# A change to a kernel

A Trainium2 kernel in Tile for eight cores. Each change is traced through the code before it is run; then its result is given, and at the end why.

## The inputs

From the reference program:

~~~python
kernel_name = 'mk_adj_resnorm_d4_adj_256_d4dc5c'
~~~

The reference program's inputs, by name, type and shape, before any split over the cores:

~~~text
x: bfloat16 [4096, 256]
adj: bfloat16 [4096, 4096]
L0_gnn_Wqkv: bfloat16 [256, 768]
L0_gnn_bqkv: bfloat16 [768]
L0_gnn_Wout: bfloat16 [256, 256]
L0_gnn_bout: bfloat16 [256]
L0_gnn_graph_bias: bfloat16 [1, 1, 1]
L1_gnn_W: bfloat16 [256, 256]
L1_gnn_a: bfloat16 [512]
L2_gnn_W: bfloat16 [256, 256]
L2_gnn_b: bfloat16 [256]
L3_gnn_W: bfloat16 [256, 256]
~~~

## The kernel

This version passes the check below. Parts that the changes do not touch are left out, as marked.

~~~python
from concourse import bass, mybir, masks
BF = mybir.dt.bfloat16
F32 = mybir.dt.float32
I32 = mybir.dt.int32
ALU = mybir.AluOpType
ACTF = mybir.ActivationFunctionType
AX = mybir.AxisListType
EPS = 1e-5
D_LO, D_HI = 1e-25, 1e30
AB_HI = 30.0
T = 4
R = 8
KV = 516
GROUP = [list(range(R))]
def input_shard_spec():
    rows = (("core_a", "core_b", "hbm"), None)
    return {"adj": rows, "x": rows}
def kernel(tc, ins, outs):
    nc = tc.nc
    pidv = nc.vector.partition_id()
    out = outs[0]
    with tc.sbuf_pool(name="keep", bufs=1) as keep, tc.sbuf_pool(name="work", bufs=2) as work:
        ET = mybir.EngineType
# ... lines 24 to 26 left out
        xo = keep.tile([128, T, 256], BF, name="xo")
        nc.sync.dma_start(out=xo[:], in_=ins["x"].rearrange("(t p) d -> p t d", p=128))
        wqkv = keep.tile([128, 2, 768], BF, name="wqkv")
        bqk = keep.tile([128, 4], BF, name="bqk")
        bvr = keep.tile([1, 256], BF, name="bvr")
        gb = keep.tile([128, 1], BF, name="gb")
        ident = keep.tile([128, 128], BF, name="ident")
        qblk = keep.tile([128, 2, T, 2, 128], BF, name="qblk")
        a12 = keep.tile([128, 2, 2], BF, name="a12")
        a12s = keep.tile([128, 4], BF, name="a12s")
        bias0 = keep.tile([128, 256], BF, name="bias0")
        bias2 = keep.tile([128, 256], BF, name="bias2")
        wout = keep.tile([128, 2, 256], BF, name="wout")
        w1 = keep.tile([128, 2, 260], BF, name="w1")
        w2n = keep.tile([128, 2, 256], BF, name="w2n")
        w3 = keep.tile([128, 2, 256], BF, name="w3")
        eps = keep.tile([128, 1], F32, name="eps")
        nc.vector.memset(eps[:], EPS)
        onesc = keep.tile([128, 1], BF, name="onesc")
        nc.vector.memset(onesc[:], 1.0)
        onesr = keep.tile([1, 128], BF, name="onesr")
        nc.vector.memset(onesr[:], 1.0)
        bqkf = keep.tile([128, 4], F32, name="bqkf")
        gbf = keep.tile([128, 1], F32, name="gbf")
        adjT = [keep.tile([128, R, 512], BF, name=f"adjT{t}") for t in range(T)]
        kvs_all = keep.tile([128, T, KV], BF, name="kvs")
        kvs = [kvs_all[:, t, :] for t in range(T)]
        kva = [keep.tile([128, R, KV], BF, name=f"kva{t}") for t in range(T)]
        s1 = [keep.tile([128, 259], BF, name=f"s1_{t}") for t in range(T)]
        e1 = [keep.tile([128, R, 260], BF, name=f"e1_{t}") for t in range(T)]
        s2 = [keep.tile([128, 258], BF, name=f"s2_{t}") for t in range(T)]
        s3 = [keep.tile([128, 256], BF, name=f"s3_{t}") for t in range(T)]
        s4 = [keep.tile([128, 256], BF, name=f"s4_{t}") for t in range(T)]
        cb = keep.tile([128, 512], F32, name="cb")
        eb = keep.tile([128, 512], BF, name="eb")
        xb = keep.tile([128, T, 256], F32, name="xb")
        xn = keep.tile([128, T, 256], BF, name="xn")
        x2p = keep.tile([128, T, 256], F32, name="x2p")
        deg = keep.tile([128, T], F32, name="deg")
        dinv = keep.tile([128, T], F32, name="dinv")
        dinv2 = keep.tile([128, T], F32, name="dinv2")
        av = keep.tile([128, T], F32, name="av")
        w2T = keep.tile([128, 2, 256], BF, name="w2T")
        wa1r = keep.tile([128, 2, 2, 128], BF, name="wa1r")
        bad = keep.tile([128, T], F32, name="bad")
        flag = keep.tile([1, 1], I32, name="flag")
        shared = [a[:] for g in (kva, e1) for a in g]
        adjq = ins["adj"].rearrange("(q p) c -> q p c", p=128)
        outv = out[:, :].rearrange("(r t p) f -> t p r f", r=R, p=128)
        def gather(dst, src, cc, k):
            dst = dst[:, :, 0:src.shape[-1]]
            inc = cc.remote_dma_broadcast_einops(dst, src[:], remote_sem=cc.sems[k], repeat="R p f -> S p R f")
            cc.wait_inc(cc.sems[k], inc, acquire=[dst])
        def rsqrt(o, i, bias):
            nc.scalar.activation(o, i, ACTF.Ln, bias=bias)
            nc.scalar.activation(o, o, ACTF.Exp, scale=-0.5)
        def ln_tiles():
            return work.tile([128, 6], F32, name="st"), work.tile([128, 2], F32, name="mv"), work.tile([128, 1], F32, name="rs")
        def layernorm(src_ap, dst):
            st, mv, rs = ln_tiles()
            nc.vector.bn_stats(out=st[:], in_=src_ap)
            nc.vector.bn_aggr(out=mv[:], in_=st[:])
            rsqrt(rs[:], mv[:, 1:2], eps[:])
            nc.vector.tensor_scalar(out=dst, in0=src_ap, scalar1=mv[:, 0:1], scalar2=rs[:], op0=ALU.subtract, op1=ALU.mult)
        def transposed_stages(psum, src_bf):
            tp = psum.tile([128, 2, 128], BF, name="xtp", tag="ep", bufs=1)
            for k in range(2):
                nc.tensor.transpose(tp[:, k, :], src_bf[:, k * 128:(k + 1) * 128], ident[:])
            yield
            xt = work.tile([128, 2, 128], BF, name="xt")
            nc.scalar.copy(xt[:], tp[:])
            return xt
        def transposed(psum, src_bf, tag="ep"):
            tp = psum.tile([128, 2, 128], BF, name="xtp", tag=tag, bufs=2 if tag == "tp" else 1)
            for k in range(2):
                nc.tensor.transpose(tp[:, k, :], src_bf[:, k * 128:(k + 1) * 128], ident[:])
            xt = work.tile([128, 2, 128], BF, name="xt")
            nc.scalar.copy(xt[:], tp[:])
            return xt
        def accumulators(psa):
            return [psa.tile([128, 512], F32, name="accs", tag=f"accs{q}", bufs=1) for q in range(T)]
        def l0_head(acc, t, slow):
            a4 = acc[:, 0:260].rearrange("p (h c) -> p h c", h=4)
            den = work.tile([128, 4], F32, name="den")
            rc = work.tile([128, 4], F32, name="rc")
            nc.vector.reciprocal(rc[:], a4[:, :, 64])
            nc.vector.tensor_copy(den[:], a4[:, :, 64])
            if not slow:
                nc.vector.tensor_copy(deg[:, t:t + 1], acc[:, 260:261])
            o = work.tile([128, 4, 64], BF, name="o")
            nc.vector.tensor_tensor(out=o[:], in0=a4[:, :, 0:64], in1=rc[:].unsqueeze(2).to_broadcast([128, 4, 64]), op=ALU.mult)
            return den, o
        late_flags = []
        def l0_epilogue(ps, den, o, t, slow, cc):
            ot = yield from transposed_stages(ps, o[:].rearrange("p h c -> p (h c)"))
            yield
            py = ps.tile([128, 256], F32, name="py", tag="ep", bufs=1)
            for k in range(2):
                nc.tensor.matmul(py[:], lhsT=ot[:, k, :], rhs=wout[:, k, :], start=(k == 0), stop=(k == 1))
            yield
            y = work.tile([128, 256], F32, name="y")
# ... lines 128 to 147 left out
            pw = ps.tile([128, 386], F32, name="pw", tag="ep", bufs=1)
            for k in range(2):
                nc.tensor.matmul(pw[:, 0:258], lhsT=x1T[:, k, :], rhs=w1[:, k, 0:258], start=(k == 0), stop=False, skip_group_check=True)
            for k in range(2):
                nc.tensor.matmul(pw[:, 256:258], lhsT=x1T[:, k, :], rhs=w1[:, k, 258:260], start=False, stop=(k == 1), skip_group_check=True)
            if not slow:
                for k in range(2):
# ... lines 155 to 166 left out
            else:
                B = work.tile([128, 1], F32, name="B")
# ... lines 169 to 173 left out
            nc.vector.tensor_tensor(out=s1[t][:, 258:259], in0=pw[:, 257:258], in1=s1[t][:, 257:258], op=ALU.subtract)
            gather(e1[t], s1[t], cc, 4 + t)
            if not slow:
                ok = work.tile([128, 6], F32, name="ok")
# ... lines 178 to 180 left out
                def flags():
                    nc.gpsimd.tensor_tensor(out=ok[:, 4:6], in0=ok[:, 4:6], in1=ok[:, 4:6], op=ALU.mult)
                    nc.gpsimd.tensor_scalar(out=ok[:, 4:6], in0=ok[:, 4:6], scalar1=AB_HI * AB_HI, scalar2=None, op0=ALU.is_lt)
                    hi = work.tile([128, 4], F32, name="hi")
                    nc.gpsimd.tensor_scalar(out=hi[:], in0=den[:], scalar1=D_HI, scalar2=None, op0=ALU.is_lt)
                    nc.gpsimd.tensor_scalar(out=ok[:, 0:4], in0=den[:], scalar1=D_LO, scalar2=None, op0=ALU.is_gt)
                    nc.gpsimd.tensor_tensor(out=ok[:, 0:4], in0=ok[:, 0:4], in1=hi[:], op=ALU.mult)
                    nc.gpsimd.tensor_tensor(out=ok[:, 0:2], in0=ok[:, 0:2], in1=ok[:, 2:4], op=ALU.mult)
                    nc.gpsimd.tensor_tensor(out=ok[:, 0:2], in0=ok[:, 0:2], in1=ok[:, 4:6], op=ALU.mult)
                    nc.gpsimd.tensor_tensor(out=ok[:, 0:1], in0=ok[:, 0:1], in1=ok[:, 1:2], op=ALU.mult)
                    nc.gpsimd.tensor_scalar(out=bad[:, t:t + 1], in0=ok[:, 0:1], scalar1=-1.0, scalar2=1.0, op0=ALU.mult, op1=ALU.add)
                if t >= 2:
                    late_flags.append(flags)
# ... lines 194 to 196 left out
        def l1_epilogue(ps, acc, t, cc, spaced=True):
            rc = work.tile([128, 1], F32, name="rc1")
            nc.vector.reciprocal(rc[:], acc[:, 256:257])
            y = work.tile([128, 256], F32, name="y")
# ... lines 201 to 214 left out
            pz = ps.tile([128, 256], F32, name="pz", tag=("acc", "ep")[t % 2], bufs=1)
# ... lines 216 to 218 left out
            nc.vector.tensor_scalar(out=s2[t][:, 0:256], in0=pz[:], scalar1=dinv2[:, t:t + 1], scalar2=None, op0=ALU.mult)
            nc.gpsimd.tensor_copy(s2[t][:, 256:258], bad[:, t:t + 1].to_broadcast([128, 2]))
            gather(kva[t], s2[t], cc, 8 + t)
            nc.gpsimd.tensor_tensor(out=x2p[:, t, :], in0=xn[:, t, :], in1=bias2[:], op=ALU.add)
            yield
        def l2_epilogue(ps, acc, t, cc):
            y = work.tile([128, 256], F32, name="y")
# ... lines 226 to 238 left out
            pz = ps.tile([128, 256], F32, name="pz", tag=("acc", "ep")[t % 2], bufs=1)
            for k in range(2):
                nc.tensor.matmul(pz[:], lhsT=x3T[:, k, :], rhs=w3[:, k, :], start=(k == 0), stop=(k == 1))
            nc.vector.tensor_scalar(out=s3[t][:], in0=pz[:], scalar1=dinv[:, t:t + 1], scalar2=None, op0=ALU.mult)
            gather(e1[t], s3[t], cc, 12 + t)
            yield
        def l3_epilogue(ps, acc, t, cc):
            hr = work.tile([128, 256], F32, name="hr")
            nc.scalar.activation(hr[:], acc[:, 0:256], ACTF.Relu, scale=dinv[:, t:t + 1])
            y = work.tile([128, 256], F32, name="y")
            nc.vector.tensor_tensor(out=y[:], in0=hr[:], in1=xn[:, t, :], op=ALU.add)
            layernorm(y[:], s4[t][:])
            gather(kva[t], s4[t], cc, 16 + t)
            nc.sync.dma_start(out=outv[t], in_=kva[t][:, :, 0:256])
            yield
        def propagate(ps, psa, src, epilogue, cc, active, advance, middle=None):
            acc = accumulators(psa)
            def part(t, q, last=False):
                for r in range(R):
                    nc.tensor.matmul(acc[q][:, 0:256], lhsT=adjT[t][:, r, q * 128:(q + 1) * 128], rhs=src[t][:, r, 0:256], start=(t == 0 and r == 0), stop=(t == T - 1 and r == R - 1))
                    if r % 4 == 3:
                        advance()
# ... lines 261 to 264 left out
            for q in range(T):
                if q >= 2:
                    part(1, q)
                for t in range(2, T):
                    part(t, q)
                active.append(epilogue(ps, acc[q], q, cc))
        def sum_flags(ps):
            pfl = ps.tile([1, R], F32, name="pfl", tag="ep", bufs=1)
            for t in range(T):
                nc.tensor.matmul(pfl[:], lhsT=onesc[:], rhs=kva[t][:, :, 256], start=(t == 0), stop=(t == T - 1))
            fl = work.tile([1, 1], F32, name="fl")
            nc.vector.tensor_reduce(out=fl[:], in_=pfl[:], op=ALU.add, axis=AX.X)
            nc.vector.tensor_copy(flag[:], fl[:])
        def tail_layers(ps, psa, cc, active, advance, middle=None):
            propagate(ps, psa, kva, l2_epilogue, cc, active, advance)
            propagate(ps, psa, e1, l3_epilogue, cc, active, advance, middle)
            while active:
                advance()
        def slow_path():
            with (tc.psum_pool(name="ps", bufs=2) as ps, tc.psum_pool(name="psa", bufs=1) as psa,
                  tc.sbuf_pool(name="slow", bufs=1) as sl,
                  tc.collective(replica_groups=GROUP, shared_outs=shared, sems=20) as cc):
                na = sl.tile([128, R, T, 128], BF, name="na")
                mk = sl.tile([128, R, T, 128], BF, name="mk")
                s = sl.tile([128, T, R, 128], F32, name="s")
                p = sl.tile([128, T, R, 128], BF, name="p")
                ones = sl.tile([128, 128], BF, name="ones")
                nc.vector.memset(ones[:], 1.0)
                def chunks():
                    for t in range(T):
                        for g in (0, 4):
                            yield t, g, s[:, t, g:g + 4, :], na[:, g:g + 4, t, :], mk[:, g:g + 4, t, :]
                def masked(sc, mc, big):
                    pen = sl.tile([128, 4, 128], F32, name="pen", bufs=2)
                    nc.vector.tensor_scalar(out=pen[:], in0=mc, scalar1=big, scalar2=-big, op0=ALU.mult, op1=ALU.add)
                    nc.vector.tensor_tensor(out=sc, in0=sc, in1=mc, op=ALU.mult)
                    nc.vector.tensor_tensor(out=sc, in0=sc, in1=pen[:], op=ALU.add)
                def softmax_sum(acc_ap, rhs):
                    m = sl.tile([128, 1], F32, name="m")
                    flat = s[:].rearrange("p t r c -> p (t r c)")
                    nc.vector.tensor_reduce(out=m[:], in_=flat, op=ALU.max, axis=AX.X)
                    nm = sl.tile([128, 1], F32, name="nm")
# ... lines 307 to 309 left out
                    for t in range(T):
                        tp = ps.tile([128, R, 128], BF, name="ptp", tag="tp")
                        for r in range(R):
                            nc.tensor.transpose(tp[:, r, :], p[:, t, r, :], ident[:])
                        pT = sl.tile([128, R, 128], BF, name="pT", bufs=2)
# ... lines 315 to 317 left out
                def drain(gen):
                    for _ in gen:
                        pass
                for t in range(T):
                    gather(kva[t], kvs[t], cc, t)
                for q in range(T):
                    nc.sync.dma_start(out=na[:].rearrange("p r t c -> p (r t c)"), in_=adjq[q])
                    nc.vector.tensor_scalar(out=mk[:], in0=na[:], scalar1=0.0, scalar2=None, op0=ALU.not_equal)
                    o4 = sl.tile([128, 260], F32, name="o4")
                    for hd in range(4):
                        pr, hh = hd // 2, hd % 2
                        for t, g, sc, nac, mc in chunks():
                            S = psa.tile([128, 4, 128], F32, name="Sq", tag="accs0")
                            for r in range(4):
                                nc.tensor.matmul(S[:, r, :], lhsT=qblk[:, pr, q, hh, :], rhs=kva[t][:, g + r, pr * 128:(pr + 1) * 128], start=True, stop=True, skip_group_check=True)
                            gba = sl.tile([128, 4, 128], F32, name="gba", bufs=2)
                            nc.vector.tensor_scalar(out=gba[:], in0=nac, scalar1=gbf[:], scalar2=None, op0=ALU.mult)
                            nc.vector.scalar_tensor_tensor(out=sc, in0=S[:], scalar=0.125, in1=gba[:], op0=ALU.mult, op1=ALU.add)
                            masked(sc, mc, 1e9)
                        acc = psa.tile([128, 512], F32, name="acch", tag="accs1")
                        softmax_sum(acc[:, 0:65], lambda t, r: kva[t][:, r, 256 + hd * 65:256 + (hd + 1) * 65])
                        nc.vector.tensor_copy(o4[:, hd * 65:(hd + 1) * 65], acc[:, 0:65])
                    den, o = l0_head(o4, q, True)
                    drain(l0_epilogue(ps, den, o, q, True, cc))
                bf = sl.tile([128, T, R, 2], F32, name="bf")
                for t in range(T):
                    nc.vector.tensor_copy(bf[:, t], e1[t][:, :, 257:259])
                for q in range(T):
                    nc.sync.dma_start(out=na[:].rearrange("p r t c -> p (r t c)"), in_=adjq[q])
                    nc.vector.tensor_scalar(out=mk[:], in0=na[:], scalar1=0.0, scalar2=None, op0=ALU.is_gt)
                    own = mk[:, bass.ds(pidv, 1), q, :]
                    nc.vector.tensor_tensor(out=own, in0=own, in1=ident[:].unsqueeze(1), op=ALU.max)
                    for t, g, sc, nac, mc in chunks():
                        S = psa.tile([128, 4, 128], F32, name="bq", tag="accs0")
                        for r in range(4):
                            for x in range(2):
                                dg = sl.tile([128, 128], BF, name="dg", bufs=2)
                                nc.vector.tensor_scalar(out=dg[:], in0=ident[:], scalar1=bf[:, t, g + r, x:x + 1], scalar2=None, op0=ALU.mult)
                                nc.tensor.matmul(S[:, r, :], lhsT=ones[:], rhs=dg[:], start=(x == 0), stop=(x == 1), skip_group_check=True)
                        z = sl.tile([128, 4, 128], F32, name="z", bufs=2)
# ... lines 358 to 360 left out
                    acc = psa.tile([128, 512], F32, name="acch", tag="accs1")
                    softmax_sum(acc[:, 0:257], lambda t, r: e1[t][:, r, 0:257])
                    h1 = sl.tile([128, 257], F32, name="h1", tag=f"h1_{q}")
                    nc.vector.tensor_copy(h1[:], acc[:, 0:257])
                    drain(l1_epilogue(ps, h1, q, cc))
                active = []
                def advance():
                    for a in list(active):
                        drain(a)
                        active.remove(a)
                tail_layers(ps, psa, cc, active, advance)
        with tc.psum_pool(name="ps", bufs=2) as ps, tc.collective(replica_groups=GROUP, shared_outs=shared, sems=21) as cc:
            psa_open = tc.psum_pool(name="psa", bufs=1, reuse_waits="tile")
            with tc.sbuf_pool(name="m0p", bufs=1) as m0p:
                m0 = [m0p.tile([128, R, 512], BF, name=f"m0_{t}") for t in range(T)]
                fac = {}
                bbs = {}
                def factors_sum(t):
                    bbs[t] = work.tile([128, R], F32, name="bb", tag=f"bb{t}", bufs=1)
                    nc.vector.tensor_tensor(out=bbs[t][:], in0=e1[t][:, :, 257], in1=e1[t][:, :, 258], op=ALU.add)
                def factors(t):
                    if t not in bbs:
                        factors_sum(t)
                    bb = bbs[t]
                    Ff = work.tile([128, R], F32, name="Ff", tag=f"Ff{t}", bufs=1)
                    nc.scalar.activation(Ff[:], bb[:], ACTF.Exp, scale=-0.8)
                    lf = work.tile([128, R], F32, name="lf", tag=f"lf{t}", bufs=1)
                    nc.vector.tensor_scalar(out=lf[:], in0=bb[:], scalar1=-0.8, scalar2=None, op0=ALU.mult)
                    fac[t] = (Ff, lf)
                with tc.sbuf_pool(name="l0", bufs=1) as l0, tc.psum_pool(name="pss", bufs=2) as pss:
                    anat = [l0.tile([128, R, T, 128], BF, name="anat", tag="anat", bufs=2) for q in range(T)]
                    def load_adj(eng, q):
                        eng.dma_start(out=anat[q][:].rearrange("p r t c -> p (r t c)"), in_=adjq[q])
                    wqkv_in = ins["L0_gnn_Wqkv"].rearrange("(k p) n -> p k n", p=128)
                    def load_wqkv(eng, c):
                        eng.dma_start(out=wqkv[:, :, c * 256:(c + 1) * 256], in_=wqkv_in[:, :, c * 256:(c + 1) * 256])
                    load_wqkv(nc.scalar, 1)
                    load_wqkv(nc.sync, 2)
                    load_wqkv(nc.sync, 0)
                    with nc.allow_non_contiguous_dma(reason="small vectors"):
                        nc.scalar.dma_start(out=bqk[:], in_=ins["L0_gnn_bqkv"][0:512].rearrange("(c p) -> p c", p=128))
                        nc.scalar.dma_start(out=bvr[:], in_=ins["L0_gnn_bqkv"][512:768].rearrange("(o n) -> o n", o=1))
                        nc.scalar.dma_start(out=gb[:], in_=ins["L0_gnn_graph_bias"].rearrange("a b c -> a (b c)").to_broadcast([128, 1]))
                    def load_first(eng, h):
                        eng.dma_start(out=anat[0][:, 4 * h:4 * h + 4].rearrange("p r t c -> p (r t c)"), in_=adjq[0][:, 2048 * h:2048 * h + 2048])
                    load_first(nc.sync, 0)
                    masks.make_identity(nc, ident[:])
                    nc.vector.memset(kvs_all[:, :, 256:516].rearrange("p t (h c) -> p t h c", h=4)[:, :, :, 64:65], 1.0)
                    wz = l0.tile([128, 512], BF, name="wz", tag="pe", bufs=3)
                    nc.vector.memset(wz[:], 0.0)
                    nc.vector.memset(qblk[:], 0.0)
                    wps = ps.tile([128, 512], F32, name="wps", tag="ep", bufs=1)
                    for _ in range(5):
                        nc.tensor.matmul(wps[:], lhsT=wz[:, 0:128], rhs=wz[:], start=True, stop=True)
                    xoT = l0.tile([128, 2, 512], BF, name="xoT")
                    tp = ps.tile([128, 2, 128], BF, name="tp0", tag="tp")
# ... lines 417 to 419 left out
                    def rest_transposed():
                        for k in range(2):
                            tp = ps.tile([128, 3, 128], BF, name="tpr", tag="tp")
                            for t in range(1, T):
                                nc.tensor.transpose(tp[:, t - 1, :], xo[:, t, k * 128:(k + 1) * 128], ident[:])
                            (nc.vector.tensor_copy if k == 0 else nc.scalar.copy)(xoT[:, k, 128:512], tp[:].rearrange("p t c -> p (t c)"))
                    nc.vector.tensor_copy(bqkf[:], bqk[:])
                    steps = [(q, t) for q in range(T) for t in range(T)]
                    items = [(q, t, r) for (q, t) in steps for r in range(0, R, 2)]
                    tps, ees, nzs, mms, Ss, pes, pms, accs = {}, {}, {}, {}, {}, {}, {}, {}
                    PE_BIAS = (6,)
                    def b_transpose(n):
                        if n < len(steps):
                            q, t = steps[n]
                            tps[n] = ps.tile([128, R, 128], BF, name="tpa", tag="tp")
                            for r in range(R):
                                nc.tensor.transpose(tps[n][:, r, :], anat[q][:, r, t, :], ident[:])
                    def b_copy(n):
                        if n < len(steps):
                            q, t = steps[n]
                            nc.vector.tensor_copy(adjT[t][:, :, q * 128:(q + 1) * 128], tps[n][:])
                    def b_exp(n):
                        if n < len(steps):
                            ees[n] = l0.tile([128, 6, 128], BF, name="ee", bufs=2)
                            nc.scalar.activation(ees[n][:, 0:6, :], tps[n][:, 0:6, :], ACTF.Exp, scale=gbf[:])
                    def b_nonzero(n):
                        if n < len(steps):
                            q, t = steps[n]
                            nzs[n] = l0.tile([128, R, 128], BF, name="nz", bufs=2)
                            nc.vector.tensor_scalar(out=nzs[n][:], in0=adjT[t][:, :, q * 128:(q + 1) * 128], scalar1=0.0, scalar2=None, op0=ALU.not_equal)
                    def b_mask(n):
                        if n < len(steps):
                            mms[n] = l0.tile([128, 6, 128], BF, name="mm", bufs=2)
                            nc.vector.tensor_tensor(out=mms[n][:, 0:6, :], in0=ees.pop(n)[:, 0:6, :], in1=nzs[n][:, 0:6, :], op=ALU.mult)
                    def b_mask1(n):
                        q, t = steps[n]
                        qc = slice(q * 128, (q + 1) * 128)
                        nc.gpsimd.tensor_scalar(out=m0[t][:, :, qc], in0=adjT[t][:, :, qc], scalar1=0.0, scalar2=None, op0=ALU.is_gt)
                    def own_mask1(n):
                        q, t = steps[n]
                        if t == q:
                            own = m0[t][:, bass.ds(pidv, 1), q * 128:(q + 1) * 128]
                            nc.vector.tensor_tensor(out=own, in0=own, in1=ident[:].unsqueeze(1), op=ALU.max)
                    def scores(n):
                        if n < len(items):
                            q, t, r = items[n]
                            Ss[n] = pss.tile([128, 4, 2, 128], F32, name="S", tag="S", bufs=2)
                            if r in PE_BIAS:
                                for i in range(2):
                                    for hh in range(2):
                                        nc.tensor.matmul(Ss[n][:, 2 * hh:2 * hh + 2, i, :], lhsT=anat[q][:, r + i, t, :], rhs=gbi[:], start=(i == 0), stop=False, skip_group_check=True)
                            for i in range(2):
                                for pr in range(2):
                                    for hh in range(2):
                                        pp = slice(hh * 64, hh * 64 + 64)
                                        nc.tensor.matmul(Ss[n][:, 2 * hh + pr, i, :], lhsT=kva[t][pp, r + i, pr * 128:(pr + 1) * 128], rhs=qblk[pp, pr, q, hh, :], start=(r not in PE_BIAS), stop=True, skip_group_check=True)
                    def expo(n):
                        pes[n] = l0.tile([128, 4, 2, 128], BF, name="pe", tag="pe", bufs=3)
                        nc.scalar.activation(pes[n][:], Ss.pop(n)[:], ACTF.Exp, scale=0.125)
                    def mask(n):
                        q, t, r = items[n]
                        pms[n] = l0.tile([128, 4, 2, 128], BF, name="pm", bufs=4)
                        nc.vector.tensor_tensor(out=pms[n][:], in0=pes.pop(n)[:], in1=(nzs if r in PE_BIAS else mms)[n // 4][:, r:r + 2, :].unsqueeze(1).to_broadcast([128, 4, 2, 128]), op=ALU.mult)
                    def values(n):
                        q, t, r = items[n]
                        if t == 0 and r == 0:
                            accs[q] = ps.tile([128, 261], F32, name="acc", tag="acc", bufs=1)
                        acc, pm = accs[q], pms.pop(n)
                        for i in range(2):
                            first, last = (t == 0 and r + i == 0), (t == T - 1 and r + i == R - 1)
                            for hd in range(4):
                                nc.tensor.matmul(acc[:, hd * 65:(hd + 1) * 65], lhsT=pm[:, 2 * (hd % 2) + hd // 2, i, :], rhs=kva[t][:, r + i, 256 + hd * 65:256 + (hd + 1) * 65], start=(first and hd == 0), stop=last, skip_group_check=True)
                            nc.tensor.matmul(acc[:, 260:261], lhsT=adjT[t][:, r + i, q * 128:(q + 1) * 128], rhs=onesc[:], start=False, stop=last, skip_group_check=True)
                    pk0 = pss.tile([128, 2, 128], F32, name="pk0", tag="S", bufs=2)
                    pkr = pss.tile([128, 2, 512], F32, name="pkr", tag="S", bufs=2)
                    def keys(dst, c0, c1):
                        for pr in range(2):
                            for k in range(2):
                                nc.tensor.matmul(dst[:, pr, 0:c1 - c0], lhsT=wqkv[:, k, 256 + pr * 128:256 + (pr + 1) * 128], rhs=xoT[:, k, c0:c1], start=(k == 0), stop=(k == 1), skip_group_check=True)
                    def key_bias(src, t0, t1):
                        for pr in range(2):
                            if pr and t0 == 0:
                                nc.scalar.activation(kvs_all[:, 0, 128:256], src[:, 1, :], ACTF.Identity, bias=bqkf[:, 3:4])
                                continue
                            nc.vector.tensor_scalar(out=kvs_all[:, t0:t1, pr * 128:(pr + 1) * 128], in0=src[:, pr, 0:(t1 - t0) * 128].rearrange("p (t c) -> p t c", t=t1 - t0), scalar1=bqkf[:, 2 + pr:3 + pr], scalar2=None, op0=ALU.add)
                    def own_v(t, tag):
                        pv = ps.tile([128, 256], F32, name="pv", tag=tag, bufs=1)
                        for k in range(2):
                            nc.tensor.matmul(pv[:], lhsT=xoT[:, k, t * 128:(t + 1) * 128], rhs=wqkv[:, k, 512:768], start=(k == 0), stop=False)
                        nc.tensor.matmul(pv[:], lhsT=onesr[:], rhs=bvr[:], start=False, stop=True)
                        v4 = kvs[t][:, 256:516].rearrange("p (h c) -> p h c", h=4)
                        nc.scalar.copy(v4[:, :, 0:64], pv[:].rearrange("p (h c) -> p h c", h=4))
                    def own_q(q0, q1):
                        n = (q1 - q0) * 128
                        for pr in range(2):
                            pq = ps.tile([128, q1 - q0, 128], F32, name="pq", tag="acc" if q0 + pr == 0 else "ep", bufs=1)
                            for k in range(2):
                                nc.tensor.matmul(pq[:], lhsT=wqkv[:, k, pr * 128:(pr + 1) * 128], rhs=xoT[:, k, q0 * 128:q1 * 128], start=(k == 0), stop=(k == 1))
                            yield
                            for hh in range(2):
                                pp = slice(hh * 64, hh * 64 + 64)
                                if pr == 0:
                                    nc.vector.tensor_scalar(out=qblk[pp, pr, q0:q1, hh, :], in0=pq[pp, :, :], scalar1=bqkf[pp, pr:pr + 1], scalar2=None, op0=ALU.add)
                                else:
                                    nc.scalar.activation(qblk[pp, pr, q0:q1, hh, :], pq[pp, :, :], ACTF.Identity, bias=bqkf[pp, pr:pr + 1])
                            yield
                            if pr == 0:
                                yield
                    keys(pk0, 0, 128)
                    key_bias(pk0, 0, 1)
                    gather(kva[0], kvs[0][:, 0:256], cc, 0)
                    load_first(nc.gpsimd, 1)
                    for _ in own_q(0, 1):
                        pass
                    rest_transposed()
                    own_v(0, "ep")
                    inc = cc.remote_dma_broadcast_einops(kva[0][:, :, 256:KV], kvs[0][:, 256:KV], remote_sem=cc.sems[20], repeat="R p f -> S p R f")
                    cc.wait_inc(cc.sems[20], inc, acquire=[kva[0][:, :, 256:KV]])
                    nc.vector.tensor_copy(gbf[:], gb[:])
                    gbi = l0.tile([128, 2, 128], BF, name="gbi")
                    for i in range(2):
                        nc.vector.tensor_scalar(out=gbi[:, i, :], in0=ident[:], scalar1=gbf[:], scalar2=8.0, op0=ALU.mult, op1=ALU.mult)
                    keys(pkr, 128, 512)
                    key_bias(pkr, 1, 4)
                    for t in range(1, T):
                        own_v(t, ("acc", "ep")[t % 2])
                        gather(kva[t], kvs[t], cc, t)
                    def first_step(h):
                        if h == 0:
                            tps[0] = ps.tile([128, R, 128], BF, name="tpa", tag="tp")
                            ees[0] = l0.tile([128, 6, 128], BF, name="ee", bufs=2)
                            nzs[0] = l0.tile([128, R, 128], BF, name="nz", bufs=2)
                            mms[0] = l0.tile([128, 6, 128], BF, name="mm", bufs=2)
                        a, b, c = 4 * h, 4 * h + 4, min(4 * h + 4, 6)
                        for r in range(a, b):
                            nc.tensor.transpose(tps[0][:, r, :], anat[0][:, r, 0, :], ident[:])
                        nc.scalar.activation(ees[0][:, a:c, :], tps[0][:, a:c, :], ACTF.Exp, scale=gbf[:])
                        nc.vector.tensor_copy(adjT[0][:, a:b, 0:128], tps[0][:, a:b, :])
                        nc.vector.tensor_scalar(out=nzs[0][:, a:b, :], in0=adjT[0][:, a:b, 0:128], scalar1=0.0, scalar2=None, op0=ALU.not_equal)
                        nc.vector.tensor_tensor(out=mms[0][:, a:c, :], in0=ees[0][:, a:c, :], in1=nzs[0][:, a:c, :], op=ALU.mult)
                    scores(0)
                    expo(0)
                    first_step(0)
                    load_adj(nc.gpsimd, 1)
                    with nc.allow_non_contiguous_dma(reason="small vectors"):
                        nc.gpsimd.dma_start(out=bias0[:], in_=ins["L0_gnn_bout"].rearrange("(o n) -> o n", o=1).to_broadcast([128, 256]))
                        nc.gpsimd.dma_start(out=bias2[:], in_=ins["L2_gnn_b"].rearrange("(o n) -> o n", o=1).to_broadcast([128, 256]))
                    nc.gpsimd.dma_start(out=w1[:, :, 0:256], in_=ins["L1_gnn_W"].rearrange("(k p) n -> p k n", p=128))
                    nc.gpsimd.dma_start(out=w2n[:], in_=ins["L2_gnn_W"].rearrange("(k p) n -> p k n", p=128))
                    with nc.allow_non_contiguous_dma(reason="small vector"):
                        nc.gpsimd.dma_start(out=a12s[:], in_=ins["L1_gnn_a"].rearrange("(c p) -> p c", p=128))
                    nc.gpsimd.dma_start(out=wout[:], in_=ins["L0_gnn_Wout"].rearrange("(k p) n -> p k n", p=128))
                    nc.gpsimd.dma_start(out=w3[:], in_=ins["L3_gnn_W"].rearrange("(k p) n -> p k n", p=128))
                    def later_weights():
                        yield from own_q(1, T)
                        for t in range(T):
                            nc.gpsimd.tensor_tensor(out=xb[:, t, :], in0=xo[:, t, :], in1=bias0[:], op=ALU.add)
                        nc.vector.tensor_copy(a12[:], a12s[:].rearrange("p (s k) -> p k s", s=2))
                        w1T = l0.tile([128, 2, 256], BF, name="w1T")
                        for (src, dst) in ((w1, w1T), (w2n, w2T)):
                            tp = ps.tile([128, 2, 256], BF, name="tpw", tag="ep", bufs=1)
                            for a in range(2):
                                for b in range(2):
                                    nc.tensor.transpose(tp[:, b, a * 128:(a + 1) * 128], src[:, a, b * 128:(b + 1) * 128], ident[:])
                            yield
                            nc.vector.tensor_copy(dst[:], tp[:])
                            yield
                            if src is w1:
                                yield
                        for k in range(2):
                            pa = ps.tile([128, 2], F32, name="pa", tag="ep", bufs=1)
                            for c in range(2):
                                nc.tensor.matmul(pa[:], lhsT=w1T[:, c, k * 128:(k + 1) * 128], rhs=a12[:, c, :], start=(c == 0), stop=(c == 1))
                            yield
                            nc.vector.tensor_copy(w1[:, k, 256:258], pa[:])
                            nc.vector.tensor_tensor(out=w1[:, k, 258:260], in0=pa[:], in1=w1[:, k, 256:258], op=ALU.subtract)
                            for x in range(2):
                                nc.vector.tensor_copy(wa1r[:, k, x, :], w1[:, k, 256 + 2 * x:257 + 2 * x].to_broadcast([128, 128]))
                            if k == 0:
                                yield
                    load_adj(nc.sync, 2)
                    load_adj(nc.sync, 3)
                    extra = None
                    def finish_values(m):
                        values(m)
                        q = items[m][0]
                        if m % 16 == 15:
                            return l0_epilogue(ps, *l0_head(accs[q], q, False), q, False, cc)
                    for n, (q, t, r) in enumerate(items):
                        st, i = n // 4, n % 4
                        scores(n + 1)
                        if n:
                            expo(n)
                        fresh = finish_values(n - 2) if n > 1 else None
                        if i == 0 and st:
                            b_copy(st + 1)
                            if st > 3:
                                own_mask1(st - 4)
                        mask(n)
                        if n == 1:
                            first_step(1)
                            b_transpose(1)
                        elif n == 2:
                            b_copy(1)
                            b_nonzero(1)
                            b_transpose(2)
                            b_exp(1)
                        elif i == 1:
                            b_transpose(st + 2)
                            b_nonzero(st + 1)
                        elif i == 2:
                            b_exp(st + 1)
                        elif i == 3:
                            b_mask(st + 1)
                            b_mask1(st)
                        if n == 55:
                            factors_sum(0)
                            factors_sum(1)
                        if n == 58:
                            factors(0)
                            factors(1)
                        if n == 2:
                            fresh = later_weights()
                        if fresh:
                            for _ in extra or ():
                                pass
                            extra = fresh
                        elif extra:
                            next(extra, None)
                    for _ in extra:
                        pass
                    finish_values(len(items) - 2)
                    last = finish_values(len(items) - 1)
                def degree_scales():
                    rsqrt(dinv[:], deg[:], 0.0)
                    yield
                    zz = work.tile([128, T], F32, name="zz")
                    nc.vector.tensor_scalar(out=zz[:], in0=deg[:], scalar1=0.0, scalar2=None, op0=ALU.is_equal)
                    dd = work.tile([128, T], F32, name="dd")
                    nc.vector.tensor_tensor(out=dd[:], in0=deg[:], in1=zz[:], op=ALU.add)
                    yield
                    rsqrt(dd[:], dd[:], 0.0)
                    yield
                    yield
                    nc.vector.tensor_scalar(out=zz[:], in0=zz[:], scalar1=-1.0, scalar2=1.0, op0=ALU.mult, op1=ALU.add)
                    nc.vector.tensor_tensor(out=dinv2[:], in0=dd[:], in1=zz[:], op=ALU.mult)
                with tc.sbuf_pool(name="l1", bufs=1, reuse_waits="tile") as l1:
                    psa = psa_open.__enter__()
                    acc = accumulators(psa)
                    def engine(r, k):
                        if r % 3 == 1:
                            return "dve" if (k < 4 and k % 2 == 0) or (k >= half and r == 4) else "act"
                        return "pool" if r == 3 or r == 6 and not first3 <= k < half else "dve"
                    exps = []
                    def prepare(k):
                        t, r0, nr, q0, q1 = tasks[k]
                        if t not in fac:
                            factors(t)
                        if k >= second3:
                            return pfs[k - second3 + first3]
                        q1 = 4 if t == 3 else q1
                        c, n = slice(q0 * 128, q1 * 128), (q1 - q0) * 128
                        pf = l1.tile([128, nr, n], BF, name="pf", tag="pf3" if t == 3 else "pf", bufs=4 if t == 3 else 6)
                        before = list(exps)
                        exps.clear()
                        for i in range(nr):
                            r = r0 + i
                            if engine(r, k) == "act":
                                rl = l1.tile([128, n], F32, name="rl", tag="rl", bufs=4)
                                nc.scalar.activation(rl[:], cb[:, c], ACTF.Relu, bias=fac[t][1][:, r:r + 1])
                                exps.append((pf[:, i, :], rl))
                            elif engine(r, k) == "pool":
                                nc.gpsimd.tensor_scalar(out=pf[:, i, :], in0=eb[:, c], scalar1=fac[t][0][:, r:r + 1], scalar2=1.0, op0=ALU.mult, op1=ALU.max)
                        if k in (late - 1, second3 - 1):
                            before += exps
# ... lines 695 to 698 left out
                    def products(t, r0, nr, q0, q1, pm):
                        for r in range(r0, r0 + nr):
                            for q in range(q0, q1):
                                nc.tensor.matmul(acc[q][:, 0:257], lhsT=pm[:, r - r0, (q - q0) * 128:(q - q0 + 1) * 128], rhs=e1[t][:, r, 0:257], start=(t == 0 and r == 0), stop=(t == T - 1 and r == R - 1))
                    active = [last]
                    def advance():
                        for g in list(active):
                            try:
                                next(g)
                            except StopIteration:
                                active.remove(g)
# ... lines 710 to 720 left out
                    def apply_mask(t, r, nr, q0, q1, pf):
                        pm = l1.tile([128, nr, (q1 - q0) * 128], BF, name="pm1", tag="pm1", bufs=8)
                        nc.vector.tensor_tensor(out=pm[:], in0=pf[:, :, 256:512] if t == 3 and q0 else pf[:, :, 0:(q1 - q0) * 128], in1=m0[t][:, r:r + nr, q0 * 128:q1 * 128], op=ALU.mult)
                        return t, r, nr, q0, q1, pm
                    for _ in range(2):
                        advance()
                    def prepare_ahead(k):
                        for a in range(k, min(k + 4, len(tasks) if k >= late else late)):
                            if a not in pfs:
                                pfs[a] = prepare(a)
                    def finish_factors(k):
                        t, r, nr, q0, q1 = tasks[k]
                        c, pf = slice(q0 * 128, (4 if t == 3 else q1) * 128), pfs[k]
                        for i in range(nr):
                            if engine(r + i, k) == "dve":
                                nc.vector.tensor_scalar(out=pf[:, i, :], in0=eb[:, c], scalar1=fac[t][0][:, r + i:r + i + 1], scalar2=1.0, op0=ALU.mult, op1=ALU.max)
                            advance()
# ... lines 738 to 758 left out
                    def mask_of(k):
                        masked.append(apply_mask(*tasks[k], pfs[k]))
                    def product():
                        products(*masked.pop(0))
                    g0, g1 = l1_epilogue(ps, acc[0], 0, cc, False), l1_epilogue(ps, acc[1], 1, cc, False)
                    mask_of(half)
                    next(g0)
# ... lines 766 to 788 left out
                    late_flags.clear()
                    active += [l1_epilogue(ps, acc[2], 2, cc), l1_epilogue(ps, acc[3], 3, cc)]
            tail_layers(ps, psa, cc, active, advance, lambda: sum_flags(ps))
            psa_open.__exit__(None, None, None)
            early.__exit__(None, None, None)
        need = nc.values_load(flag[0:1, 0:1], min_val=0, max_val=4096)
        with tc.If(need > 0):
            slow_path()
~~~

## The check

Each version is built for the chip and then run in the instruction-level simulator with its race detector on. The run must end, and the outputs must be finite and agree with the reference within bounds. A version can fail by a data race, a semaphore race, a deadlock, NaN or inf, wrong values, a read of memory that it has not written, or a refusal by the build. The simulator fills memory that was never written with NaN and refuses most reads of bytes that still belong to an earlier tile. Tile gives a tile its slot at its first write; tiles of one tag take their slots in the order in which the code first writes them, while other ready work may be reordered; a deadlock over slots is found when the kernel is built.

## Change 1, to the kernel above

~~~diff
--- before.py
+++ after.py
@@ -539,11 +539,6 @@
                     gbi = l0.tile([128, 2, 128], BF, name="gbi")
                     for i in range(2):
                         nc.vector.tensor_scalar(out=gbi[:, i, :], in0=ident[:], scalar1=gbf[:], scalar2=8.0, op0=ALU.mult, op1=ALU.mult)
-                    keys(pkr, 128, 512)
-                    key_bias(pkr, 1, 4)
-                    for t in range(1, T):
-                        own_v(t, ("acc", "ep")[t % 2])
-                        gather(kva[t], kvs[t], cc, t)
                     def first_step(h):
                         if h == 0:
                             tps[0] = ps.tile([128, R, 128], BF, name="tpa", tag="tp")
@@ -553,23 +548,31 @@
                         a, b, c = 4 * h, 4 * h + 4, min(4 * h + 4, 6)
                         for r in range(a, b):
                             nc.tensor.transpose(tps[0][:, r, :], anat[0][:, r, 0, :], ident[:])
+                        nc.vector.tensor_copy(adjT[0][:, a:b, 0:128], tps[0][:, a:b, :])
                         nc.scalar.activation(ees[0][:, a:c, :], tps[0][:, a:c, :], ACTF.Exp, scale=gbf[:])
-                        nc.vector.tensor_copy(adjT[0][:, a:b, 0:128], tps[0][:, a:b, :])
                         nc.vector.tensor_scalar(out=nzs[0][:, a:b, :], in0=adjT[0][:, a:b, 0:128], scalar1=0.0, scalar2=None, op0=ALU.not_equal)
                         nc.vector.tensor_tensor(out=mms[0][:, a:c, :], in0=ees[0][:, a:c, :], in1=nzs[0][:, a:c, :], op=ALU.mult)
+                    def own_values(t):
+                        own_v(t, ("acc", "ep")[t % 2])
+                        gather(kva[t], kvs[t], cc, t)
+                    keys(pkr, 128, 512)
+                    key_bias(pkr, 1, 4)
                     scores(0)
                     expo(0)
+                    own_values(1)
+                    own_values(2)
                     first_step(0)
-                    load_adj(nc.gpsimd, 1)
-                    with nc.allow_non_contiguous_dma(reason="small vectors"):
-                        nc.gpsimd.dma_start(out=bias0[:], in_=ins["L0_gnn_bout"].rearrange("(o n) -> o n", o=1).to_broadcast([128, 256]))
-                        nc.gpsimd.dma_start(out=bias2[:], in_=ins["L2_gnn_b"].rearrange("(o n) -> o n", o=1).to_broadcast([128, 256]))
-                    nc.gpsimd.dma_start(out=w1[:, :, 0:256], in_=ins["L1_gnn_W"].rearrange("(k p) n -> p k n", p=128))
-                    nc.gpsimd.dma_start(out=w2n[:], in_=ins["L2_gnn_W"].rearrange("(k p) n -> p k n", p=128))
-                    with nc.allow_non_contiguous_dma(reason="small vector"):
-                        nc.gpsimd.dma_start(out=a12s[:], in_=ins["L1_gnn_a"].rearrange("(c p) -> p c", p=128))
-                    nc.gpsimd.dma_start(out=wout[:], in_=ins["L0_gnn_Wout"].rearrange("(k p) n -> p k n", p=128))
-                    nc.gpsimd.dma_start(out=w3[:], in_=ins["L3_gnn_W"].rearrange("(k p) n -> p k n", p=128))
+                    def later_loads():
+                        load_adj(nc.gpsimd, 1)
+                        with nc.allow_non_contiguous_dma(reason="small vectors"):
+                            nc.gpsimd.dma_start(out=bias0[:], in_=ins["L0_gnn_bout"].rearrange("(o n) -> o n", o=1).to_broadcast([128, 256]))
+                            nc.gpsimd.dma_start(out=bias2[:], in_=ins["L2_gnn_b"].rearrange("(o n) -> o n", o=1).to_broadcast([128, 256]))
+                        nc.gpsimd.dma_start(out=w1[:, :, 0:256], in_=ins["L1_gnn_W"].rearrange("(k p) n -> p k n", p=128))
+                        nc.gpsimd.dma_start(out=w2n[:], in_=ins["L2_gnn_W"].rearrange("(k p) n -> p k n", p=128))
+                        with nc.allow_non_contiguous_dma(reason="small vector"):
+                            nc.gpsimd.dma_start(out=a12s[:], in_=ins["L1_gnn_a"].rearrange("(c p) -> p c", p=128))
+                        nc.gpsimd.dma_start(out=wout[:], in_=ins["L0_gnn_Wout"].rearrange("(k p) n -> p k n", p=128))
+                        nc.gpsimd.dma_start(out=w3[:], in_=ins["L3_gnn_W"].rearrange("(k p) n -> p k n", p=128))
                     def later_weights():
                         yield from own_q(1, T)
                         for t in range(T):
@@ -597,8 +600,6 @@
                                 nc.vector.tensor_copy(wa1r[:, k, x, :], w1[:, k, 256 + 2 * x:257 + 2 * x].to_broadcast([128, 128]))
                             if k == 0:
                                 yield
-                    load_adj(nc.sync, 2)
-                    load_adj(nc.sync, 3)
                     extra = None
                     def finish_values(m):
                         values(m)
@@ -616,20 +617,26 @@
                             if st > 3:
                                 own_mask1(st - 4)
                         mask(n)
-                        if n == 1:
+                        if n == 0:
+                            own_values(3)
+                            later_loads()
+                            load_adj(nc.sync, 2)
+                            load_adj(nc.sync, 3)
+                        elif n == 1:
                             first_step(1)
                             b_transpose(1)
                         elif n == 2:
                             b_copy(1)
                             b_nonzero(1)
                             b_transpose(2)
-                            b_exp(1)
                         elif i == 1:
                             b_transpose(st + 2)
                             b_nonzero(st + 1)
                         elif i == 2:
                             b_exp(st + 1)
                         elif i == 3:
+                            if n == 3:
+                                b_exp(1)
                             b_mask(st + 1)
                             b_mask1(st)
                         if n == 55:
~~~

### Trace

1. Hunks in order.
   - Hunk 1 removes `keys(pkr, 128, 512)`, `key_bias(pkr, 1, 4)` and the `own_v`/`gather` loop for t = 1..3 from before `first_step`. It touches tags "S", "ep" and "acc", tile `kvs_all` and `cc.sems[1..3]`.
   - Hunk 2a puts the DVE copy of `tps[0]` before the ACT exponential in `first_step`.
   - Hunk 2b defines `own_values(t)` and runs `keys`, `key_bias`, `scores(0)`, `expo(0)`, `own_values(1)`, `own_values(2)`, `first_step(0)`.
   - Hunk 2c wraps the GpSimd-queue loads in `later_loads()`.
   - Hunk 3 removes `load_adj(nc.sync, 2)` and `load_adj(nc.sync, 3)` from before the loop.
   - Hunk 4 adds an `n == 0` branch with `own_values(3)`, `later_loads()` and the two sync loads. It also moves `b_exp(1)` from n = 2 to n = 3, just before `b_mask(1)`.

2. Names and call order. `own_values` closes over `own_v`, `gather`, `kva`, `kvs` and `cc`, all defined earlier. `later_loads` is defined before the loop. The branch becomes `if n == 0 / elif n == 1 / elif n == 2 / elif i == 1 / ...`. The old code took no arm at n = 0, because i = 0, so nothing is displaced. At n = 3, i = 3 reaches the last arm, where `if n == 3: b_exp(1)` runs before `b_mask(st + 1)` = `b_mask(1)`. So `ees[1]` exists when `ees.pop(1)` is called, and `nzs[1]` was made at n = 2.

3. Tag "S", bufs=2, two banks per slot. First writes in order are `pk0`, `pkr`, `Ss[0]`, `Ss[1]`. Does `scores(0)` wait on something that now comes later? `Ss[0]` takes the slot of `pk0`, whose readers are in `key_bias(pk0, 0, 1)`, long before. `Ss[1]` (traced at n = 0) takes the slot of `pkr`, whose readers are the two `nc.vector.tensor_scalar` calls of `key_bias(pkr, 1, 4)`; the ACT arm needs `t0 == 0`. Both precede it. `Ss[2]` at n = 1 needs `expo(0)`, already traced. The order of this tag is unchanged by the edit.

4. Tags "ep" and "acc", one slot each. The "ep" order is `wps`, `pq` (pr = 1), `pv` t = 0, `pv` t = 1, `pv` t = 3, then `pq` from `own_q(1, T)`, which starts at n = 2. "acc" is `pq` (pr = 0), `pv` t = 2, then `accs[0]` at `values(0)`, also n = 2. Could `pv` t = 3 at n = 0 collide with a live holder? The holder before it is `pv` t = 1, freed by `nc.scalar.copy(v4[:, :, 0:64], ...)` inside `own_v(1)`. `later_weights()` is only a generator until `next(extra)` and is created at n = 2, so its first "ep" tile follows `own_values(3)`. No accumulator is open in "acc" when `pv` t = 2 uses it, since `accs[0]` is written two trips later.

5. PSUM total: "tp" 2 banks, "ep" 1, "acc" 1, "S" 2 × 2 = 4, sum 8. No tile was added, and `psa` is entered only after `pss` closes.

6. Tag "tp", bufs=2, with `b_exp(1)` later. First writes are `tp0`, `tpr`, `tpr`, `tps[0]`, `tps[1]` (n = 1), `tps[2]` (n = 2), `tps[3]` (n = 5). `tps[2]` takes the slot of `tps[0]`, last read in `first_step(1)` at n = 1. Does the PE then block on an exponential queued behind it? `tps[3]` needs `tps[1]`, read by `b_copy(1)` at n = 2 and `b_exp(1)` at n = 3, both traced before n = 5. On ACT, n = 3 runs `expo(3)` and then `b_exp(1)`; `expo(3)` needs `scores(3)`, traced at n = 2, ahead of the `b_transpose(2)` of that trip. Every wait points backward in trace order.

7. "ee" has bufs=2. `ees[0]` is in `first_step(0)`, `ees[1]` at n = 3, `ees[2]` at n = 6. `ees[2]` waits on the last use of `ees[0]`, the mask product in `first_step(1)` at n = 1. `mms[1]`, made at n = 3, is first read by `mask(4)` at n = 4. The deferral therefore stays ahead of its reader.

8. `first_step` swap. DVE and ACT both read one PSUM bank of `tps[0]`, which the Trainium skill (PSUM page) calls a collision even for two reads if simultaneous. Is anything left unordered? Tile tracks same-bank pairs of two engines within a tensor and serializes them, so the swap only turns the order around. The `adjT[0]` writer still precedes its `not_equal` reader. `mask(0)` and `mask(1)` read `mms[0]` columns 0:4, written by `first_step(0)`; `mask(2)` reads 4:6 after `first_step(1)` at n = 1; `mask(3)` has r = 6, uses `nzs[0]` 6:8, also from `first_step(1)`.

9. Gathered data. `scores(0)` reads `kva[0]` columns 0:256, acquired by `gather(kva[0], ..., cc, 0)`. `values(0)` at n = 2 reads columns 256:516, acquired on `cc.sems[20]`. `items[4]` is (0, 1, 0), so `scores(4)` at n = 3 is the first to read `kva[1]`; t = 2 starts at `scores(8)`, n = 7; t = 3 at `scores(12)`, n = 11. `own_values(3)` at n = 0 is ahead of that by eleven trips.

10. Does a cross-core cycle arise, now that PE does `scores(0)`, which waits for other cores, ahead of `own_v(1..3)`? What every core sends for `sems[0]` comes from `key_bias(pk0, 0, 1)`, and for `sems[20]` from `own_v(0, "ep")`. Both lie before `scores(0)` on every core and need no gathered data. `gather` 1 then waits on `own_v(1)`, which waits on `scores(0)`, which waits on `sems[0]` only. `scores(1)` also needs only index 0 and precedes `own_v(3)`. The chain goes one way.

11. Semaphores. The gathers keep indices 0, 20, 1, 2, 3 in that order, with later layers at 4 to 19. Each index is used once in this collective, so no wait can be met by another transfer's increment. Each `wait_inc` moved together with its broadcast.

12. Source bytes. `kvs[t][:, 0:256]` for t = 1..3 comes from `key_bias(pkr, 1, 4)`, which is before `own_values(1)`. Columns 256:516 come from `own_v(t)` and the memset of the ones column. `own_v(2)` writes `kvs_all[:, 2, ...]` while the gather of t = 1 may read `kvs_all[:, 1, ...]`; the byte ranges are disjoint.

13. Moved loads. `anat` has bufs=2: `anat[0]` and `anat[1]` fill both slots, and `anat[2]` waits until `anat[0]` is released. First-write order is still 0, 1, 2, 3, because `later_loads()` precedes the sync loads at n = 0. The wait of `load_adj(nc.sync, 2)` runs through the q = 0 readers: transposes of steps 0 to 3 and the bias matmuls of items with r = 6, the last being item 15. Does anything those need sit behind it on the sync queue? Besides `load_adj(nc.sync, 3)`, the printed lines put no further sync DMA before the last epilogue, and gather 3 is traced ahead of `load_adj(nc.sync, 2)`. Its own readers start with step 8. `anat[1]` is first read by `b_transpose(4)` at n = 9.

14. Weights. `w1`, `w2n`, `a12s` and `bias0` are written by `later_loads()` at n = 0; their first printed readers are in `later_weights()`, after the yields of `own_q(1, T)`, from n = 3 on. `wout` and `w3` are read in epilogues much later. The parts of `l0_epilogue` left out run after n = 16, so the moved loads precede them as well.

15. Weighing. The edit is a reordering with no new operands, sizes or semaphore uses. The riskiest new access is the late `b_exp(1)` read of `tps[1]` with `tps[2]` already in flight; it closes because `tps[3]`, the next holder of that slot, comes only with `b_transpose(st + 2)` at n = 5. Next is `own_values(3)` sharing "ep" with `later_weights()`, closed by the generator starting at n = 2. No fault is found, and the forecast is a pass.

Verdict before the run: it passes the check (chance of passing: 88 in 100).

### Result

The version passed the check.

## Why change 1 passed

A near version deadlocked:

~~~text
concourse.bass_interp.DeadlockException: Deadlock detected!
Tile anat_193 (needed by I-307, InstDMACopy from kernel.py::393) is waiting for a slot of tag 'anat' (without tag= or offset=, a tile's tag is its name) of pool 'l0' (bufs=2); all of that tag's slots are held by anat_190, anat_192.
If the tiles on a line above must be live at the same time, raise bufs= for their tag or give some of them another tag.
Core 0, ins I-326, InstDMACopy from kernel.py::393 deadlocked waiting for instruction I-307, InstDMACopy from kernel.py::393 to start in instruction I-326
[cut]
~~~

From that version to this one:

~~~diff
--- before.py
+++ after.py
@@ -601,6 +601,4 @@
                             if k == 0:
                                 yield
-                    load_adj(nc.sync, 2)
-                    load_adj(nc.sync, 3)
                     extra = None
                     def finish_values(m):
@@ -623,4 +621,6 @@
                             own_values(3)
                             later_loads()
+                            load_adj(nc.sync, 2)
+                            load_adj(nc.sync, 3)
                         elif n == 1:
                             first_step(1)
~~~

The easiest place to break was the order in which the "anat" tiles are first written. The tag has `bufs=2`, and the code and the checker's stated rule give slots in that order. The passing version calls `later_loads()`, whose first line is `load_adj(nc.gpsimd, 1)`, before `load_adj(nc.sync, 2)` and `load_adj(nc.sync, 3)` at n = 0. The order is 0, 1, 2, 3, and q = 0 can finish with `anat[1]` already loading.

The near version left the two sync loads before the loop, so the order was 0, 2, 3, 1. Its message agrees: `anat_193` (likely `anat[3]`) waits while `anat_190` and `anat_192` (likely `anat[0]` and `anat[2]`) hold both slots, and I-326 (likely the load of `anat[1]`) waits for I-307 to start.

The code closes the cycle. `anat[0]` is last read by `scores(15)`, traced at n = 14, behind `b_transpose(4)` at n = 9, which reads `anat[1]`. Even if `scores(15)` ran first, `anat[1]` would need `anat[2]` or `anat[3]` released, and their transposes follow those of `anat[1]` in tag "tp". Tile found this while building, so nothing reached a chip.

The trace in hindsight. The forecast was right. Step 13 decided it: it states the first-write order 0, 1, 2, 3 and names `later_loads()` ahead of the sync loads as the reason.

Step 4's "which starts at n = 2" is false. At n = 2 `later_weights()` is only assigned to `extra`; its first `next` is at n = 3. Step 15 repeats this in "the generator starting at n = 2". The order in tag "ep" is unaffected. Step 14's "from n = 3 on" fits only that first `next`: `own_q(1, T)` yields five times, so the reads it speaks of start at n = 8, still after the loads.

Step 15 names the late `b_exp(1)` as the riskiest access, while the near version shows that the load order of "anat" was the narrow place. The pass settles the doubts of steps 6, 8 and 10 for the checker only. Step 14 touched left-out parts of `l0_epilogue`, but only for their position.

To carry over. When loads into tiles that share one tag are moved into functions or loop branches, list the order of first writes again and check that no later-needed tile takes a slot ahead of one whose reads must come before that slot can be released.
